# A change to a kernel

A Trainium2 kernel in raw Bass. Each change is traced through the code before it is run; then its result is given, and at the end why.

## The inputs

From the reference program:

~~~python
kernel_name = 'mk_adaln_d1_jaxref_r8_c58ec4'
~~~

The reference program's inputs, by name, type and shape:

~~~text
L0_attn_x: float32 [8, 512, 128]
L0_attn_wq: float32 [1024, 128]
L0_attn_wk: float32 [1024, 128]
L0_attn_wv: float32 [1024, 128]
L0_attn_wo: float32 [128, 1024]
L0_ffn_g_shared: float32 [128]
L0_ffn_W1_s: float32 [2, 128, 512]
L0_ffn_b1_s: float32 [2, 512]
L0_ffn_W2_s: float32 [2, 512, 128]
L0_ffn_b2_s: float32 [2, 128]
L0_ffn_g_routed: float32 [128]
L0_ffn_W1_r: float32 [8, 128, 512]
L0_ffn_b1_r: float32 [8, 512]
L0_ffn_W2_r: float32 [8, 512, 128]
L0_ffn_b2_r: float32 [8, 128]
L0_ffn_centroids: float32 [128, 8]
L0_c: float32 [8, 128]
L0_wmod: float32 [128, 768]
~~~

## The kernel

This version passes the check below. Parts that the changes do not touch are left out, as marked.

~~~python
from contextlib import ExitStack
import concourse.bass as bass
from concourse import mybir
F32 = mybir.dt.float32
F32R = mybir.dt.float32r
ACT = mybir.ActivationFunctionType
ALU = mybir.AluOpType
AX = mybir.AxisListType
ds = bass.ds
P = 128
BATCH, SEQ, C = 8, 512, 128
HEADS, DH = 16, 64
CHUNKS = HEADS
GT = SEQ // HEADS
NPOS = GT * CHUNKS
QUADS = BATCH * SEQ // P
GQ = P // GT
QB = SEQ // P
IT = NPOS // P
KQ = GQ * IT
PAIR = 2
KN = PAIR * KQ
GN = PAIR * GQ
E_S, E_R, HID = 2, 8, 512
E = E_S + E_R
HT = HID // P
EPS_LN = 1e-5
EPS_RMS = float(2.0 ** -23)
NEG = -1.0
TOPK = 2
RING_S, RING_T, RING_P = 2, 2, 4
STEPS = QUADS // PAIR
T_LAG = 3
QK_AT, V_AT = (0, 4, 8, 12), (2, 5, 9, 11)
Y_AT = (13, 15)
PV_LAG = 10
FN, PN = 4 * PAIR, GN // 2
RING_G, RING_O = 4, 3
class Count:
    def __init__(self, eng, n):
        self.eng, self.n = eng, n
    def __call__(self, sem, per, count):
        if isinstance(self.n, int):
            if self.n * per + count > 0:
                self.eng.wait_ge(sem, self.n * per + count)
        else:
            self.eng.wait_ge(sem, self.n * per + count)
def chain(eng, sem):
    seen = [0]
    def link(ins):
        seen[0] += 1
        ins.then_inc(sem, 1)
        eng.wait_ge(sem, seen[0])
    return link
def prepare(nc, t, dram):
    with ExitStack() as ctx:
        sem = lambda name: ctx.enter_context(nc.semaphore(name))
        sb = lambda name, shape, dt=F32: ctx.enter_context(nc.sbuf_tensor(name, shape, dt))
# ... lines 59 to 61 left out
        modB_copied, var_ready, std_ready, z_ready, zT_done, hT_ready = map(
            sem, ("modB_copied", "var_ready", "std_ready", "z_ready", "zT_done", "hT_ready"))
# ... lines 64 to 69 left out
        pmod = ctx.enter_context(nc.psum_tensor("pmod", [P, 2, 512], F32))
        pT = ctx.enter_context(nc.psum_tensor("pT", [P, 2, 512], F32))
        pm = ctx.enter_context(nc.psum_tensor("pm", [P, 2, BATCH], F32))
        block = ctx.enter_context(nc.Block())
        @block.sync
        def _(sp):
            sp.dma_start(cT[:], dram["cT"]).then_inc(loaded_c, 16)
            sp.dma_start(wmod[:], dram["wmod"]).then_inc(loaded_c, 16)
            sp.dma_start(t["x"][:], dram["x"].rearrange("(q p) c -> p q c", p=P)).then_inc(loaded_x, 16)
            for name in ("wq", "wk", "wv", "wo"):
                sp.dma_start(t[name][:], dram[name + "T"]).then_inc(loaded_w, 16)
            sp.wait_ge(loaded_w, 4 * 16)
            sp.wait_ge(loaded_x, 16)
        @block.gpsimd
        def _(pool):
            link = chain(pool, pchain)
            link(pool.memset(t["ident"][:], 0.0))
            pool.affine_select(out=t["ident"][:], in_=t["ident"][:], compare_op=ALU.not_equal, fill=1.0,
                               base=0, pattern=[[-1, P]], channel_multiplier=1).then_inc(ident_ready, 1)
            link(pool.memset(t["hT"][:, QUADS:QUADS + 2, :], 0.0))
        @block.scalar
        def _(act):
            act.wait_ge(loaded_c, 32)
            act.activation(ec[:], cT[:], ACT.Exp, scale=NEG).then_inc(exp_c, 1)
            for b in range(BATCH):
                act.wait_ge(modB_done, b + 1)
                act.activation(t["modB"][:, :, b, :], pmod[:, b % 2, :].rearrange("p (k c) -> p k c", c=C),
                               ACT.Copy).then_inc(modB_copied, 1)
            act.wait_ge(var_ready, 1)
            act.activation(t["rstd"][:], t["var"][:], ACT.Sqrt).then_inc(std_ready, 1)
        @block.tensor
        def _(pe):
            pe.wait_ge(silu_ready, 1)
            for k in range(2):
                mm = pe.matmul(pm[:, k, :], wmod[:, k * C:(k + 1) * C], sc[:], start=True, stop=True)
            mm.then_inc(modT_done, 1)
            pe.wait_ge(silu_ready, 2)
            for b in range(BATCH):
                if b >= 2:
                    pe.wait_ge(modB_copied, b - 1)
                pe.matmul(pmod[:, b % 2, :], scB[:, b, :], wmod[:, 2 * C:6 * C], start=True,
                          stop=True).then_inc(modB_done, 1)
            pe.wait_ge(ident_ready, 1)
            for b in range(BATCH):
                pe.wait_ge(z_ready, b + 1)
                if b >= 2:
                    pe.wait_ge(hT_ready, b - 1)
                for q in range(QB):
                    mm = pe.transpose(pT[:, b % 2, q * P:(q + 1) * P], z[:, b % 2, q, :], t["ident"][:])
                mm.then_inc(zT_done, 1)
        @block.vector
        def _(dve):
            link = chain(dve, dchain)
            dve.wait_ge(exp_c, 1)
            link(dve.tensor_scalar(ec[:], ec[:], 1.0, None, ALU.add))
            link(dve.reciprocal(ec[:], ec[:]))
            dve.tensor_tensor(sc[:], ec[:], cT[:], ALU.mult).then_inc(silu_ready, 1)
            dve.wait_ge(silu_ready, 1)
            dve.tensor_copy(scB[:], sc[:].unsqueeze(2).to_broadcast([P, BATCH, P])).then_inc(silu_ready, 1)
            dve.wait_ge(loaded_x, 16)
            layernorm_stats(dve, link, t)
            dve.tensor_scalar(t["var"][:], t["var"][:], EPS_LN, None, ALU.add).then_inc(var_ready, 1)
            dve.wait_ge(modT_done, 1)
            link(dve.tensor_copy(t["saT"][:], pm[:, 0, :]))
            link(dve.tensor_scalar(t["caT"][:], pm[:, 1, :], 1.0, None, ALU.add))
            dve.wait_ge(std_ready, 1)
            link(dve.reciprocal(t["rstd"][:], t["rstd"][:]))
            for b in range(BATCH + 1):
                if b < BATCH:
                    if b >= 2:
                        dve.wait_ge(zT_done, b - 1)
                    for q in range(QB):
                        k = b * QB + q
                        ins = dve.tensor_scalar(z[:, b % 2, q, :], t["x"][:, k, :], t["mean"][:, k:k + 1],
                                                t["rstd"][:, k:k + 1], ALU.subtract, ALU.mult)
                    ins.then_inc(z_ready, 1)
                if b >= 1:
                    dve.wait_ge(zT_done, b)
                    dve.tensor_scalar(t["hT"][:, (b - 1) * QB:b * QB, :].rearrange("p q c -> p (q c)"),
                                      pT[:, (b - 1) % 2, :], t["caT"][:, b - 1:b], t["saT"][:, b - 1:b],
                                      ALU.mult, ALU.add).then_inc(hT_ready, 1)
            dve.wait_ge(loaded_w, 4 * 16)
            link(dve.tensor_scalar(t["wq"][:], t["wq"][:], float(DH) ** -0.5, None, ALU.mult))
            dve.wait_ge(modB_copied, BATCH)
            for k in (0, 3):
                g = t["modB"][:, k, :, :]
                link(dve.tensor_scalar(gsign[:], g, 0.0, 2.0, ALU.is_ge, ALU.mult))
                link(dve.tensor_scalar(gsign[:], gsign[:], -1.0, None, ALU.add))
                link(dve.tensor_tensor(g, g, gsign[:], ALU.mult))
                link(dve.tensor_scalar(g, g, 0.25, None, ALU.max))
                link(dve.tensor_tensor(g, g, gsign[:], ALU.mult))
            link(dve.tensor_scalar(t["modB"][:, 2, :, :], t["modB"][:, 2, :, :], 1.0, None, ALU.add))
def layernorm_stats(dve, link, t):
    st = t["stats"]
    for q in range(QUADS):
        ins = dve.bn_stats(st[:, q, :], t["x"][:, q, :])
    link(ins)
    me, m2e, mo, m2o = (st[:, :, k] for k in (1, 2, 4, 5))
    link(dve.tensor_tensor(t["mean"][:], me, mo, ALU.add))
    link(dve.tensor_tensor(t["var"][:], me, mo, ALU.subtract))
    link(dve.tensor_scalar(t["mean"][:], t["mean"][:], 0.5, None, ALU.mult))
    link(dve.scalar_tensor_tensor(out=t["var"][:], in0=t["var"][:], scalar=C / 4.0, in1=t["var"][:],
                                  op0=ALU.mult, op1=ALU.mult))
    link(dve.tensor_tensor(t["var"][:], t["var"][:], m2e, ALU.add))
    link(dve.tensor_tensor(t["var"][:], t["var"][:], m2o, ALU.add))
    link(dve.tensor_scalar(t["var"][:], t["var"][:], 1.0 / C, None, ALU.mult))
def attend(nc, t):
    with ExitStack() as ctx:
        sem = lambda name: ctx.enter_context(nc.semaphore(name))
        sb = lambda name, shape, dt=F32: ctx.enter_context(nc.sbuf_tensor(name, shape, dt))
        psum = lambda name, n: ctx.enter_context(nc.psum_tensor(name, [P, n, 512], F32))
# ... lines 181 to 188 left out
        Q = sb("Q", [P, 2, GQ, NPOS], F32R)
        KH = sb("KH", [P, 2, GQ, NPOS], F32R)
        KL = sb("KL", [P, 2, GQ, NPOS], F32R)
        V = sb("V", [P, 2, GQ, IT, DH])
        prob = sb("prob", [P, RING_P, NPOS])
        PT = sb("PT", [P, GQ, IT, NPOS])
        O = sb("O", [P, CHUNKS // 2, P])
# ... lines 196 to 199 left out
        hT, ident = t["hT"], t["ident"]
        HALF = (slice(0, DH), slice(DH, P))
        def within(n, per, index):
            return not isinstance(n, int) or 0 <= n * per + index < STEPS * per
        def fill_of(k):
            return 4 * (k // KQ + 1) + QK_AT.index(k % KQ)
# ... lines 206 to 279 left out
        def by_group(rows):
            return ps_qk[rows, 0, :].rearrange("p (c g t) -> p c g t", c=4, g=GQ)
        def into_groups(buf, rows, par, half, odd):
            v = buf[rows, par, :, :].rearrange("p g (c o t) -> p o c g t", o=2, t=GT)
            return v[:, odd, 4 * half:4 * half + 4]
# ... lines 285 to 388 left out
        block = ctx.enter_context(nc.Block())
        @block.sync
        def _(sp):
            copy_keys(sp, -1, 1)
            with sp.Fori(0, STEPS) as n:
                for quad in range(PAIR):
                    copy_keys(sp, n, quad)
            sp.wait_ge(k_copied, 64 * (QUADS + 1))
        @block.tensor
        def _(pe):
            for k in range(KQ, KN):
                project(pe, -1, k)
            steps(pe, pe_tile)
            for k in range(KQ + 1):
                pe_tile(pe, STEPS, k)
        @block.scalar
        def _(act):
            for k in range(KQ, KN):
                act_project(act, -1, k)
            steps(act, act_tile)
            for k in range(KQ + 1):
                act_tile(act, STEPS, k)
        @block.vector
        def _(dve):
            for k in range(KQ, KN):
                dve_project(dve, -1, k)
            steps(dve, dve_tile)
            for k in range(KQ + 1):
                dve_tile(dve, STEPS, k)
        @block.gpsimd
        def _(pool):
            for quad in range(2):
                pool.tensor_copy(hq[:, quad, :], hT[:, quad, :]).then_inc(hq_ready, 1)
            steps(pool, pool_tile)
def route(nc, t, dram):
    with ExitStack() as ctx:
        sem = lambda name: ctx.enter_context(nc.semaphore(name))
        sb = lambda name, shape, dt=F32: ctx.enter_context(nc.sbuf_tensor(name, shape, dt))
        (w1_loaded, w_loaded, lower_ready, var_ready, std_ready, u_ready, ms_ready, mse_ready, rms_ready, un_ready,
         tr_done, uT_ready, unT_ready, logit_done, logit_ready, expl) = map(
            sem, ("w1_loaded", "w_loaded", "lower_ready", "var_ready2", "std_ready2", "u_ready", "ms_ready", "mse_ready",
# ... lines 430 to 433 left out
        un = sb("un", [P, 2, QB, C])
# ... lines 435 to 437 left out
        lower = sb("lower", [P, E_R, E_R])
        gt_, eq = sb("gt_", [P, QUADS, E_R, E_R]), sb("eq", [P, QUADS, E_R, E_R])
        rank, ssum = sb("rank", [P, QUADS, E_R]), sb("ssum", [P, QUADS])
        p_u = ctx.enter_context(nc.psum_tensor("p_u", [P, 2, 512], F32))
        p_n = ctx.enter_context(nc.psum_tensor("p_n", [P, 2, 512], F32))
        p_l = ctx.enter_context(nc.psum_tensor("p_l", [P, 2, 512], F32))
        block = ctx.enter_context(nc.Block())
        x, y = t["x"], t["hT"]
        @block.sync
        def _(sp):
            for name in ("cent", "g2"):
                sp.dma_start(t[name][:], dram[name]).then_inc(w_loaded, 16)
            for e in range(E_S):
                sp.dma_start(t["w1"][:, e, :], dram["w1s"][e]).then_inc(w1_loaded, 16)
                sp.dma_start(t["w2"][:, e, :, :], dram["w2s"][e].rearrange("(h p) c -> p h c", p=P)).then_inc(w_loaded, 16)
            for e in range(E_R):
                sp.dma_start(t["w1"][:, E_S + e, :], dram["w1r"][e]).then_inc(w1_loaded, 16)
                sp.dma_start(t["w2"][:, E_S + e, :, :], dram["w2r"][e].rearrange("(h p) c -> p h c", p=P)).then_inc(w_loaded, 16)
            sp.dma_start(t["b1"][:, 0:E_S * HT], dram["b1s"]).then_inc(w_loaded, 16)
            sp.dma_start(t["b1"][:, E_S * HT:], dram["b1r"]).then_inc(w_loaded, 16)
            sp.dma_start(t["b2"][0:E_S, :], dram["b2s"]).then_inc(w_loaded, 16)
            sp.dma_start(t["b2"][E_S:E, :], dram["b2r"]).then_inc(w_loaded, 16)
            sp.wait_ge(w_loaded, 16 * (6 + E))
        @block.gpsimd
        def _(pool):
            link = chain(pool, pchain)
            link(pool.memset(lower[:], 1.0))
            pool.affine_select(out=lower[:], in_=lower[:], compare_op=ALU.is_gt, fill=0.0, base=0,
                               pattern=[[1, E_R], [-1, E_R]], channel_multiplier=0).then_inc(lower_ready, 1)
        @block.scalar
        def _(act):
            act.wait_ge(var_ready, 1)
            act.activation(t["rstd"][:], t["var"][:], ACT.Sqrt).then_inc(std_ready, 1)
            for k in range(QUADS):
                if k % QB == 0:
                    act.wait_ge(u_ready, k // QB + 1)
                if k >= 2:
                    act.wait_ge(ms_ready, k - 1)
                act.activation(sq[:, k % 2, :], t["u"][:, k, :], ACT.Square, accum_out=ms[:, k:k + 1]).then_inc(ms_ready, 1)
            act.wait_ge(mse_ready, 1)
            act.activation(rr[:], rr[:], ACT.Sqrt).then_inc(rms_ready, 1)
            for b in range(BATCH + 1):
                if b < BATCH:
                    act.wait_ge(tr_done, b + 1)
                    if b >= 2:
                        act.wait_ge(logit_done, b - 1)
                    act.activation(uT[:, b % 2, :], p_u[:, b % 2, :], ACT.Copy).then_inc(uT_ready, 1)
                if b >= 1:
                    act.wait_ge(logit_done, b)
                    act.activation(logit[:, (b - 1) * QB:b * QB, :],
                                   p_l[:, (b - 1) % 2, 0:QB * E_R].rearrange("p (q e) -> p q e", e=E_R),
                                   ACT.Copy).then_inc(logit_ready, 1)
            act.wait_ge(logit_ready, BATCH)
            act.activation(logit[:], logit[:], ACT.Exp, scale=NEG).then_inc(expl, 1)
        @block.tensor
        def _(pe):
            pe.wait_ge(w_loaded, 16 * (6 + E))
            for b in range(BATCH + 1):
                if b < BATCH:
                    pe.wait_ge(un_ready, b + 1)
                    if b >= 2:
                        pe.wait_ge(uT_ready, b - 1)
                        pe.wait_ge(unT_ready, b - 1)
                    for q in range(QB):
                        pe.transpose(p_u[:, b % 2, q * P:(q + 1) * P], t["u"][:, b * QB + q, :], t["ident"][:])
                        mm = pe.transpose(p_n[:, b % 2, q * P:(q + 1) * P], un[:, b % 2, q, :], t["ident"][:])
                    mm.then_inc(tr_done, 1)
                if b >= 1:
                    pe.wait_ge(uT_ready, b)
                    if b >= 3:
                        pe.wait_ge(logit_ready, b - 2)
                    for q in range(QB):
                        mm = pe.matmul(p_l[:, (b - 1) % 2, q * E_R:(q + 1) * E_R], uT[:, (b - 1) % 2, q * P:(q + 1) * P],
                                       t["cent"][:], start=True, stop=True)
                    mm.then_inc(logit_done, 1)
        @block.vector
        def _(dve):
            link = chain(dve, dchain)
            def spread(k, b):
                return t["modB"][:, k, b, :].unsqueeze(1).to_broadcast([P, QB, C])
# ... lines 518 to 524 left out
            link(ins)
            layernorm_stats(dve, link, t)
            dve.tensor_scalar(t["var"][:], t["var"][:], EPS_LN, None, ALU.add).then_inc(var_ready, 1)
            dve.wait_ge(std_ready, 1)
            link(dve.reciprocal(t["rstd"][:], t["rstd"][:]))
            for b in range(BATCH):
# ... lines 531 to 541 left out
            for b in range(BATCH + 1):
                if b < BATCH:
                    if b >= 2:
                        dve.wait_ge(tr_done, b - 1)
                    for k in range(b * QB, (b + 1) * QB):
                        ins = dve.tensor_scalar(un[:, b % 2, k % QB, :], t["u"][:, k, :], rr[:, k:k + 1], None, ALU.mult)
                    ins.then_inc(un_ready, 1)
                if b >= 1:
                    dve.wait_ge(tr_done, b)
                    dve.tensor_copy(t["unT"][:, (b - 1) * 512:b * 512], p_n[:, (b - 1) % 2, :]).then_inc(unT_ready, 1)
            dve.wait_ge(w1_loaded, 16 * E)
            dve.wait_ge(w_loaded, 16 * (6 + E))
            link(dve.tensor_scalar(t["w1"][:, 0:E_S, :], t["w1"][:, 0:E_S, :], t["g2"][:, 0:1], None, ALU.mult))
            link(dve.tensor_scalar(t["w1"][:, E_S:E, :], t["w1"][:, E_S:E, :], t["g2"][:, 1:2], None, ALU.mult))
# ... lines 556 to 573 left out
            link(dve.memset(t["gate"][:, :, 0:E_S], 1.0))
            link(dve.tensor_tensor(t["gate"][:, :, E_S:E], rank[:], ssum[:].unsqueeze(2).to_broadcast([P, QUADS, E_R]),
                                   ALU.mult))
def mix(nc, t, dram):
    with ExitStack() as ctx:
        sem = lambda name: ctx.enter_context(nc.semaphore(name))
        sb = lambda name, shape, dt=F32: ctx.enter_context(nc.sbuf_tensor(name, shape, dt))
        h_done, g_ready, w2_done, out_taken, gq_ready, gT_done, gT_ready, acc_ready, res_ready, stored = map(
            sem, ("h_done", "g_ready", "w2_done", "out_taken", "gq_ready", "gT_done", "gT_ready", "acc_ready",
                  "res_ready", "stored"))
        G = sb("G", [P, RING_G, 512])
        acc = sb("acc", [P, QB, C])
        res = sb("res", [P, QB, C])
        gq = sb("gq", [P, QB, E])
        gT = sb("gT", [E, QB, P])
        p_h = ctx.enter_context(nc.psum_tensor("p_h", [P, RING_G, 512], F32))
        p_o = ctx.enter_context(nc.psum_tensor("p_o", [P, RING_O, 512], F32))
        p_g = ctx.enter_context(nc.psum_tensor("p_g", [P, 512], F32))
        block = ctx.enter_context(nc.Block())
        units = [(e, h) for e in range(E) for h in range(HT)]
        U = len(units)
        SUMS = 1 + E_R
        sum_of = lambda e: max(0, e - E_S + 1)
        closes = lambda u: units[u][1] == HT - 1 and units[u][0] >= E_S - 1
        @block.gpsimd
        def _(pool):
            with pool.Fori(0, BATCH) as b:
                pool.wait_ge(gT_done, b + 1)
                pool.tensor_copy(gq[:], t["gate"][:, ds(b * QB, QB), :]).then_inc(gq_ready, 1)
        @block.tensor
        def _(pe):
            pe.sem_inc(w2_done, RING_G)
            pe.sem_inc(gT_done, 1)
            with pe.Fori(0, BATCH) as b:
                pe.wait_ge(gq_ready, b + 1)
                for q in range(QB):
                    mm = pe.transpose(p_g[0:E, q * P:(q + 1) * P], gq[:, q, :], t["ident"][:])
                mm.then_inc(gT_done, 1)
                def second(u):
                    e, h = units[u]
                    s = sum_of(e)
                    first = h == 0 and e in (0, *range(E_S, E))
                    if first:
                        pe.wait_ge(out_taken, b * SUMS + s + 1)
                    if u == 0:
                        pe.wait_ge(gT_ready, b + 1)
                        for q in range(QB):
                            pe.matmul(p_o[:, s % RING_O, q * P:(q + 1) * P], gT[:, q, :], t["b2"][:], start=(q == 0),
                                      stop=False, skip_group_check=True)
                    pe.wait_ge(g_ready, b * U + u + 1)
                    for q in range(QB):
                        mm = pe.matmul(p_o[:, s % RING_O, q * P:(q + 1) * P], G[:, u % RING_G, q * P:(q + 1) * P],
                                       t["w2"][:, e, h, :], start=(first and q == 0 and u > 0), stop=closes(u),
                                       skip_group_check=True)
                    mm.then_inc(w2_done, 1)
                for u in range(U + 1):
                    if u < U:
                        e, h = units[u]
                        pe.matmul(p_h[:, u % RING_G, :], t["w1"][:, e, h * P:(h + 1) * P],
                                  t["unT"][:, ds(b * 512, 512)], start=True, stop=True).then_inc(h_done, 1)
                    if u >= 1:
                        second(u - 1)
        @block.scalar
        def _(act):
            with act.Fori(0, BATCH) as b:
                for u in range(U):
                    act.wait_ge(w2_done, b * U + u + 1)
                    act.wait_ge(h_done, b * U + u + 1)
                    act.activation(G[:, u % RING_G, :], p_h[:, u % RING_G, :], ACT.Gelu,
                                   bias=t["b1"][:, u:u + 1]).then_inc(g_ready, 1)
        @block.vector
        def _(dve):
            dve.sem_inc(out_taken, RING_O)
            with dve.Fori(0, BATCH) as b:
                dve.wait_ge(gT_done, b + 2)
                dve.tensor_copy(gT[:].rearrange("e q p -> e (q p)"), p_g[0:E, :]).then_inc(gT_ready, 1)
                for s in range(SUMS):
                    last = (E_S + s) * HT
                    if s:
                        dve.wait_ge(acc_ready, b * SUMS + s)
                    dve.wait_ge(w2_done, b * U + last + RING_G)
                    bank = p_o[:, s % RING_O, :].rearrange("p (q c) -> p q c", c=C)
                    if s == 0:
                        ins = dve.tensor_tensor(acc[:], bank, t["u"][:, ds(b * QB, QB), :], ALU.add)
                    else:
                        for q in range(QB):
                            gate = t["gate"][:].rearrange("p q e -> p (q e)")[:, ds(b * (QB * E) + q * E + E_S + s - 1, 1)]
                            ins = dve.scalar_tensor_tensor(out=acc[:, q, :], in0=bank[:, q, :], scalar=gate,
                                                           in1=acc[:, q, :], op0=ALU.mult, op1=ALU.add)
                    ins.then_inc(acc_ready, 1)
                    dve.wait_ge(acc_ready, b * SUMS + s + 1)
                    dve.sem_inc(out_taken, 1)
                dve.wait_ge(stored, b * 16 + 16)
                dve.tensor_tensor(res[:], acc[:], t["modB"][:, 3, ds(b, 1), :].to_broadcast([P, QB, C]),
                                  ALU.mult).then_inc(res_ready, 1)
                dve.wait_ge(res_ready, b * 2 + 1)
                dve.tensor_tensor(res[:], res[:], t["x"][:, ds(b * QB, QB), :], ALU.add).then_inc(res_ready, 1)
        @block.sync
        def _(sp):
            sp.sem_inc(stored, 16)
            out = dram["out"].rearrange("(b q p) c -> b p q c", q=QB, p=P)
            with sp.Fori(0, BATCH) as b:
                sp.wait_ge(res_ready, b * 2 + 2)
                sp.dma_start(out[ds(b, 1)].rearrange("b p q c -> (b p) q c"), res[:]).then_inc(stored, 16)
            sp.wait_ge(stored, 16 * (BATCH + 1))
def program(nc, dram):
    with ExitStack() as ctx:
        t = {}
        def keep(name, shape, dt=F32):
            t[name] = ctx.enter_context(nc.sbuf_tensor("t_" + name, shape, dt))
# ... lines 684 to 692 left out
        with ExitStack() as first:
            for name in ("wq", "wk", "wv", "wo"):
                t[name] = first.enter_context(nc.sbuf_tensor("t_" + name, [P, CHUNKS * DH], F32))
# ... lines 696 to 698 left out
        keep("unT", [P, QUADS * P])
        keep("w1", [P, E, HID])
        keep("w2", [P, E, HT, C])
        keep("b1", [P, E * HT])
        keep("b2", [E, C])
        keep("cent", [P, E_R])
        keep("g2", [P, 2])
        keep("gate", [P, QUADS, E])
        route(nc, t, dram)
        mix(nc, t, dram)
def kernel(L0_attn_x, L0_attn_wq, L0_attn_wk, L0_attn_wv, L0_attn_wo, L0_ffn_g_shared, L0_ffn_W1_s, L0_ffn_b1_s,
           L0_ffn_W2_s, L0_ffn_b2_s, L0_ffn_g_routed, L0_ffn_W1_r, L0_ffn_b1_r, L0_ffn_W2_r, L0_ffn_b2_r,
           L0_ffn_centroids, L0_c, L0_wmod):
    import numpy as np
    import concourse.bacc as bacc
    from concourse.bass_utils import run_bass_kernel_spmd
    a = lambda v: np.asarray(v)
    arrays = {
        "x": a(L0_attn_x).reshape(BATCH * SEQ, C),
        "wqT": a(L0_attn_wq).T, "wkT": a(L0_attn_wk).T, "wvT": a(L0_attn_wv).T,
        "woT": a(L0_attn_wo).T.reshape(CHUNKS // 2, P, C).transpose(1, 0, 2).reshape(P, CHUNKS // 2 * C),
        "cT": a(L0_c).T, "wmod": a(L0_wmod),
        "g2": np.stack([a(L0_ffn_g_shared), a(L0_ffn_g_routed)], axis=1),
        "w1s": a(L0_ffn_W1_s), "w2s": a(L0_ffn_W2_s), "w1r": a(L0_ffn_W1_r), "w2r": a(L0_ffn_W2_r),
        "b1s": a(L0_ffn_b1_s).reshape(E_S * HT, P).T, "b1r": a(L0_ffn_b1_r).reshape(E_R * HT, P).T,
        "b2s": a(L0_ffn_b2_s), "b2r": a(L0_ffn_b2_r), "cent": a(L0_ffn_centroids),
    }
    arrays = {k + "_dram": np.ascontiguousarray(v) for k, v in arrays.items()}
    nc = bacc.Bacc("TRN2", target_bir_lowering=False, num_devices=1)
    dram = {k[:-5]: nc.dram_tensor(k, v.shape, F32, kind="ExternalInput").ap() for k, v in arrays.items()}
    dram["out"] = nc.dram_tensor("out_dram", (BATCH * SEQ, C), F32, kind="ExternalOutput").ap()
    program(nc, dram)
    r = run_bass_kernel_spmd(nc, [arrays], core_ids=[0])
    return r.results[0]["out_dram"].reshape(BATCH, SEQ, C)
~~~

## The check

Each version is built for the chip and then run in the instruction-level simulator with its race detector on. The run must end, and the outputs must be finite and agree with the reference within bounds. A version can fail by a data race, a semaphore race, a deadlock, NaN or inf, wrong values, a read of memory that it has not written, or a refusal by the build. The simulator fills memory that was never written with NaN and refuses most reads of bytes that still belong to an earlier tile.

## Change 1, to the kernel above

~~~diff
--- before.py
+++ after.py
@@ -3,6 +3,7 @@
 from concourse import mybir
 F32 = mybir.dt.float32
 F32R = mybir.dt.float32r
+BF16 = mybir.dt.bfloat16
 ACT = mybir.ActivationFunctionType
 ALU = mybir.AluOpType
 AX = mybir.AxisListType
@@ -35,7 +36,8 @@
 Y_AT = (13, 15)
 PV_LAG = 10
 FN, PN = 4 * PAIR, GN // 2
-RING_G, RING_O = 4, 3
+RING_H, RING_G, RING_Y, RING_W = 2, 4, 3, 4
+W2_LAG, Y_LAG, SEL, BACK = 2, 3, 2, 8
 class Count:
     def __init__(self, eng, n):
         self.eng, self.n = eng, n
@@ -424,9 +426,9 @@
     with ExitStack() as ctx:
         sem = lambda name: ctx.enter_context(nc.semaphore(name))
         sb = lambda name, shape, dt=F32: ctx.enter_context(nc.sbuf_tensor(name, shape, dt))
-        (w1_loaded, w_loaded, lower_ready, var_ready, std_ready, u_ready, ms_ready, mse_ready, rms_ready, un_ready,
+        (small_loaded, y_used, x_ready, unT_hi, lower_ready, var_ready, std_ready, u_ready, ms_ready, mse_ready, rms_ready, un_ready,
          tr_done, uT_ready, unT_ready, logit_done, logit_ready, expl) = map(
-            sem, ("w1_loaded", "w_loaded", "lower_ready", "var_ready2", "std_ready2", "u_ready", "ms_ready", "mse_ready",
+            sem, ("small_loaded", "y_used", "x_ready", "unT_hi", "lower_ready", "var_ready2", "std_ready2", "u_ready", "ms_ready", "mse_ready",
                   "rms_ready", "un_ready", "tr_done", "uT_ready", "unT_ready", "logit_done", "logit_ready", "expl"))
         dchain, pchain = sem("dve_chain_c"), sem("pool_chain_c")
         z = sb("z2", [P, 2, QB, C])
@@ -435,8 +437,9 @@
         ms, rr = sb("ms", [P, QUADS]), sb("rr", [P, QUADS])
         uT = sb("uT", [P, 2, 512])
         logit = sb("logit", [P, QUADS, E_R])
-        lower = sb("lower", [P, E_R, E_R])
-        gt_, eq = sb("gt_", [P, QUADS, E_R, E_R]), sb("eq", [P, QUADS, E_R, E_R])
+        lower = sb("lower", [P, E_R, E_R], BF16)
+        gt_, eq = sb("gt_", [P, QUADS, E_R, E_R], BF16), sb("eq", [P, QUADS, E_R, E_R], BF16)
+        gu = sb("gu", [P, QB, C])
         rank, ssum = sb("rank", [P, QUADS, E_R]), sb("ssum", [P, QUADS])
         p_u = ctx.enter_context(nc.psum_tensor("p_u", [P, 2, 512], F32))
         p_n = ctx.enter_context(nc.psum_tensor("p_n", [P, 2, 512], F32))
@@ -445,25 +448,27 @@
         x, y = t["x"], t["hT"]
         @block.sync
         def _(sp):
-            for name in ("cent", "g2"):
-                sp.dma_start(t[name][:], dram[name]).then_inc(w_loaded, 16)
-            for e in range(E_S):
-                sp.dma_start(t["w1"][:, e, :], dram["w1s"][e]).then_inc(w1_loaded, 16)
-                sp.dma_start(t["w2"][:, e, :, :], dram["w2s"][e].rearrange("(h p) c -> p h c", p=P)).then_inc(w_loaded, 16)
-            for e in range(E_R):
-                sp.dma_start(t["w1"][:, E_S + e, :], dram["w1r"][e]).then_inc(w1_loaded, 16)
-                sp.dma_start(t["w2"][:, E_S + e, :, :], dram["w2r"][e].rearrange("(h p) c -> p h c", p=P)).then_inc(w_loaded, 16)
-            sp.dma_start(t["b1"][:, 0:E_S * HT], dram["b1s"]).then_inc(w_loaded, 16)
-            sp.dma_start(t["b1"][:, E_S * HT:], dram["b1r"]).then_inc(w_loaded, 16)
-            sp.dma_start(t["b2"][0:E_S, :], dram["b2s"]).then_inc(w_loaded, 16)
-            sp.dma_start(t["b2"][E_S:E, :], dram["b2r"]).then_inc(w_loaded, 16)
-            sp.wait_ge(w_loaded, 16 * (6 + E))
+            for name in ("cent", "g2", "b1", "b2T"):
+                sp.dma_start(t[name][:], dram[name]).then_inc(small_loaded, 16)
+            sp.wait_ge(y_used, 1)
+            for e in range(RING_W):
+                load_expert(sp, t, dram, e)
+            sp.wait_ge(small_loaded, 4 * 16)
         @block.gpsimd
         def _(pool):
             link = chain(pool, pchain)
             link(pool.memset(lower[:], 1.0))
             pool.affine_select(out=lower[:], in_=lower[:], compare_op=ALU.is_gt, fill=0.0, base=0,
                                pattern=[[1, E_R], [-1, E_R]], channel_multiplier=0).then_inc(lower_ready, 1)
+            for b in range(BATCH):
+                sl = slice(b * QB, (b + 1) * QB)
+                pool.wait_ge(u_ready, b + 1)
+                if b:
+                    pool.wait_ge(x_ready, 2 * b)
+                gb = t["modB"][:, 3, b, :].unsqueeze(1).to_broadcast([P, QB, C])
+                pool.tensor_tensor(gu[:], t["u"][:, sl, :], gb, ALU.mult).then_inc(x_ready, 1)
+                pool.wait_ge(x_ready, 2 * b + 1)
+                pool.tensor_tensor(x[:, sl, :], x[:, sl, :], gu[:], ALU.add).then_inc(x_ready, 1)
         @block.scalar
         def _(act):
             act.wait_ge(var_ready, 1)
@@ -481,6 +486,7 @@
                     act.wait_ge(tr_done, b + 1)
                     if b >= 2:
                         act.wait_ge(logit_done, b - 1)
+                    act.activation(t["unH"][:, b * 512:(b + 1) * 512], p_n[:, b % 2, :], ACT.Copy).then_inc(unT_hi, 1)
                     act.activation(uT[:, b % 2, :], p_u[:, b % 2, :], ACT.Copy).then_inc(uT_ready, 1)
                 if b >= 1:
                     act.wait_ge(logit_done, b)
@@ -491,7 +497,7 @@
             act.activation(logit[:], logit[:], ACT.Exp, scale=NEG).then_inc(expl, 1)
         @block.tensor
         def _(pe):
-            pe.wait_ge(w_loaded, 16 * (6 + E))
+            pe.wait_ge(small_loaded, 4 * 16)
             for b in range(BATCH + 1):
                 if b < BATCH:
                     pe.wait_ge(un_ready, b + 1)
@@ -522,7 +528,8 @@
             for b in range(BATCH):
                 sl = slice(b * QB, (b + 1) * QB)
                 ins = dve.tensor_tensor(x[:, sl, :], x[:, sl, :], y[:, sl, :], ALU.add)
-            link(ins)
+            ins.then_inc(y_used, 1)
+            dve.wait_ge(y_used, 1)
             layernorm_stats(dve, link, t)
             dve.tensor_scalar(t["var"][:], t["var"][:], EPS_LN, None, ALU.add).then_inc(var_ready, 1)
             dve.wait_ge(std_ready, 1)
@@ -547,12 +554,10 @@
                         ins = dve.tensor_scalar(un[:, b % 2, k % QB, :], t["u"][:, k, :], rr[:, k:k + 1], None, ALU.mult)
                     ins.then_inc(un_ready, 1)
                 if b >= 1:
-                    dve.wait_ge(tr_done, b)
-                    dve.tensor_copy(t["unT"][:, (b - 1) * 512:b * 512], p_n[:, (b - 1) % 2, :]).then_inc(unT_ready, 1)
-            dve.wait_ge(w1_loaded, 16 * E)
-            dve.wait_ge(w_loaded, 16 * (6 + E))
-            link(dve.tensor_scalar(t["w1"][:, 0:E_S, :], t["w1"][:, 0:E_S, :], t["g2"][:, 0:1], None, ALU.mult))
-            link(dve.tensor_scalar(t["w1"][:, E_S:E, :], t["w1"][:, E_S:E, :], t["g2"][:, 1:2], None, ALU.mult))
+                    dve.wait_ge(unT_hi, b)
+                    cols = slice((b - 1) * 512, b * 512)
+                    dve.tensor_tensor(t["unL"][:, cols], p_n[:, (b - 1) % 2, :], t["unH"][:, cols],
+                                      ALU.subtract).then_inc(unT_ready, 1)
             dve.wait_ge(expl, 1)
             score = logit
             link(dve.tensor_scalar(score[:], score[:], 1.0, None, ALU.add))
@@ -571,111 +576,238 @@
             link(dve.tensor_reduce(rank[:], gt_[:], AX.X, ALU.add))
             link(dve.scalar_tensor_tensor(out=rank[:], in0=rank[:], scalar=TOPK - 0.5, in1=score[:], op0=ALU.is_lt,
                                           op1=ALU.mult))
-            link(dve.memset(t["gate"][:, :, 0:E_S], 1.0))
-            link(dve.tensor_tensor(t["gate"][:, :, E_S:E], rank[:], ssum[:].unsqueeze(2).to_broadcast([P, QUADS, E_R]),
+            link(dve.tensor_tensor(t["gate"][:], rank[:], ssum[:].unsqueeze(2).to_broadcast([P, QUADS, E_R]),
                                    ALU.mult))
+def load_expert(sp, t, dram, e):
+    w1, w2, i = (dram["w1s"], dram["w2s"], e) if e < E_S else (dram["w1r"], dram["w2r"], e - E_S)
+    raw = t["hT"][:].rearrange("p q c -> p (q c)")[:, 2 * (e % RING_W) * HID:2 * (e % RING_W + 1) * HID]
+    sp.dma_start(raw[:, 0:HID], w1[i]).then_inc(t["w_loaded"], 16)
+    sp.dma_start(raw[:, HID:].rearrange("p (h c) -> p h c", h=HT), w2[i].rearrange("(h p) c -> p h c", p=P)
+                 ).then_inc(t["w_loaded"], 16)
 def mix(nc, t, dram):
     with ExitStack() as ctx:
         sem = lambda name: ctx.enter_context(nc.semaphore(name))
         sb = lambda name, shape, dt=F32: ctx.enter_context(nc.sbuf_tensor(name, shape, dt))
-        h_done, g_ready, w2_done, out_taken, gq_ready, gT_done, gT_ready, acc_ready, res_ready, stored = map(
-            sem, ("h_done", "g_ready", "w2_done", "out_taken", "gq_ready", "gT_done", "gT_ready", "acc_ready",
-                  "res_ready", "stored"))
-        G = sb("G", [P, RING_G, 512])
-        acc = sb("acc", [P, QB, C])
+        h_done, g_ready, g_hi, g_lo, w2_done = map(sem, ("h_done", "g_ready", "g_hi", "g_lo", "w2_done"))
+        y_gated, acc_done, gate_done, gate_out = sem("y_gated"), sem("acc_done"), sem("gate_done"), sem("gate_out")
+        gq_ready, gT_done, gT_hi, gT_lo, back_done, res_ready, stored = map(
+            sem, ("gq_ready", "gT_done", "gT_hi", "gT_lo", "back_done", "res_ready", "stored"))
+        w_scaled, w_hi, w_lo, sel_ready = sem("w_scaled"), sem("w_hi"), sem("w_lo"), sem("sel_ready")
+        GH, GL = sb("GH", [P, RING_G, 512], F32R), sb("GL", [P, RING_G, 512], F32R)
         res = sb("res", [P, QB, C])
-        gq = sb("gq", [P, QB, E])
-        gT = sb("gT", [E, QB, P])
-        p_h = ctx.enter_context(nc.psum_tensor("p_h", [P, RING_G, 512], F32))
-        p_o = ctx.enter_context(nc.psum_tensor("p_o", [P, RING_O, 512], F32))
-        p_g = ctx.enter_context(nc.psum_tensor("p_g", [P, 512], F32))
-        block = ctx.enter_context(nc.Block())
+        gq = sb("gq", [P, QB, E_R])
+        gT = sb("gT", [P, 512], F32R)
+        sel = sb("sel", [P, E_R, P], F32R)
+        LOW = 32
+        room = t["u"][:].rearrange("p q c -> p (q c)").rearrange("p (k n) -> p k n", n=512)
+        G, acc, part = room[:, 0:RING_G, :], room[:, RING_G, :], room[:, RING_G + 1:RING_G + 4, :]
+        psum = lambda name, n: ctx.enter_context(nc.psum_tensor(name, [P, n, 512], F32))
+        p_h, p_y, p_g, p_t = psum("p_h", RING_H), psum("p_y", RING_Y), psum("p_g", 2), psum("p_t", 1)
+        raw = t["hT"][:].rearrange("p q c -> p (q c)")
         units = [(e, h) for e in range(E) for h in range(HT)]
         U = len(units)
         SUMS = 1 + E_R
         sum_of = lambda e: max(0, e - E_S + 1)
-        closes = lambda u: units[u][1] == HT - 1 and units[u][0] >= E_S - 1
+        end_of = lambda s: (E_S + s) * HT - 1
+        def within(n, per, index):
+            return not isinstance(n, int) or 0 <= n * per + index < BATCH * per
+        def raw_of(e):
+            w = raw[:, 2 * (e % RING_W) * HID:2 * (e % RING_W + 1) * HID]
+            return w[:, 0:HID], w[:, HID:]
+        def sum_at(u, lag):
+            v = u - lag
+            for s in range(SUMS):
+                for back in (0, 1):
+                    if end_of(s) - back * U == v:
+                        return s - back * SUMS
+            return None
+        def pe_unit(pe, n, u):
+            cnt = Count(pe, n)
+            if within(n, U, u):
+                e, h = units[u]
+                if isinstance(n, int) and n == 0 and h == 0:
+                    pe.wait_ge(w_lo, 2 * (e + 1))
+                cnt(g_ready, U, u - RING_H + 1)
+                w = slice(h * P, (h + 1) * P)
+                for w1, un in (("w1H", "unH"), ("w1H", "unL"), ("w1L", "unH")):
+                    mm = pe.matmul(p_h[:, u % RING_H, :], t[w1][:, e, w], t[un][:, ds(n * 512, 512)],
+                                   start=(w1 == "w1H" and un == "unH"), stop=(w1 == "w1L"))
+                mm.then_inc(h_done, 1)
+                if u == 1:
+                    cnt(gq_ready, 1, 1)
+                    cnt(res_ready, 2, -2)
+                    for q in range(QB):
+                        mm = pe.transpose(p_t[0:E_R, 0, q * P:(q + 1) * P], gq[:, q, :], t["ident"][:])
+                    mm.then_inc(gT_done, 1)
+                s = sum_of(e)
+                if s and u == end_of(s) - SEL:
+                    if s == 1:
+                        cnt(gT_lo, 1, 1)
+                        if isinstance(n, int) and n == 0:
+                            pe.wait_ge(sel_ready, 2)
+                    cnt(gate_out, E_R, s - 2)
+                    pe.matmul(p_g[:, s % 2, :], sel[:, s - 1, :], gT[:], start=True, stop=True).then_inc(gate_done, 1)
+            v = u - W2_LAG
+            if within(n, U, v):
+                e, h = units[v % U]
+                s = sum_of(e)
+                first = (e, h) == (0, 0) or (s and h == 0)
+                closes = v % U == end_of(s)
+                if first:
+                    cnt(y_gated, SUMS, s - RING_Y + 1 if v >= 0 else s - SUMS - RING_Y + 1)
+                cnt(g_lo, U, v + 1)
+                for i, (w2, g) in enumerate((("w2H", GH), ("w2H", GL), ("w2L", GH))):
+                    mm = pe.matmul(p_y[:, s % RING_Y, :], t[w2][:, e, h * P:(h + 1) * P], g[:, v % RING_G, :],
+                                   start=bool(first and i == 0), stop=bool(closes and i == 2))
+                mm.then_inc(w2_done, 1)
+            if u == BACK and within(n, 1, -1):
+                cnt(acc_done, E_R, 0)
+                cnt(gT_lo, 1, 1 if within(n, U, u) else 0)
+                for q in range(QB):
+                    mm = pe.transpose(p_t[:, 0, q * P:(q + 1) * P], acc[:, q * P:(q + 1) * P], t["ident"][:])
+                mm.then_inc(back_done, 1)
+        def act_weights(act, e):
+            act.wait_ge(w_scaled, e + 1)
+            act.activation(t["w1H"][:, e, :], raw_of(e)[0], ACT.Copy).then_inc(w_hi, 1)
+            act.wait_ge(t["w_loaded"], 32 * (e + 1))
+            act.activation(t["w2H"][:, e, :], raw_of(e)[1], ACT.Copy).then_inc(w_hi, 1)
+        def act_unit(act, n, u):
+            cnt = Count(act, n)
+            if within(n, U, u):
+                cnt(h_done, U, u + 1)
+                cnt(g_lo, U, u - RING_G + 1)
+                act.activation(G[:, u % RING_G, :], p_h[:, u % RING_H, :], ACT.Gelu,
+                               bias=t["b1"][:, u:u + 1]).then_inc(g_ready, 1)
+                cnt(w2_done, U, u - RING_G + 1)
+                cnt(g_ready, U, u + 1)
+                act.activation(GH[:, u % RING_G, :], G[:, u % RING_G, :], ACT.Copy).then_inc(g_hi, 1)
+                if u == 2:
+                    cnt(gT_done, 1, 1)
+                    cnt(gate_done, E_R, 0)
+                    act.activation(gT[0:E_R, :], p_t[0:E_R, 0, :], ACT.Copy).then_inc(gT_hi, 1)
+        def dve_weights(dve, e):
+            for k, (hi, lo) in enumerate((("w1H", "w1L"), ("w2H", "w2L"))):
+                dve.wait_ge(w_hi, 2 * e + k + 1)
+                dve.tensor_tensor(t[lo][:, e, :], raw_of(e)[k], t[hi][:, e, :], ALU.subtract).then_inc(w_lo, 1)
+        def part_free(cnt, si):
+            before = si - 3
+            block, s = before // SUMS, before % SUMS
+            cnt(acc_done, E_R, block * E_R + max(s, 1))
+        def dve_unit(dve, n, u):
+            cnt = Count(dve, n)
+            if within(n, U, u):
+                cnt(g_hi, U, u + 1)
+                dve.tensor_tensor(GL[:, u % RING_G, :], G[:, u % RING_G, :], GH[:, u % RING_G, :],
+                                  ALU.subtract).then_inc(g_lo, 1)
+                if u == 3:
+                    cnt(gT_hi, 1, 1)
+                    dve.tensor_tensor(gT[LOW:LOW + E_R, :], p_t[0:E_R, 0, :], gT[0:E_R, :],
+                                      ALU.subtract).then_inc(gT_lo, 1)
+            si = sum_at(u, Y_LAG - 1)
+            if si is not None and si % SUMS and within(n, SUMS, si):
+                s = si % SUMS
+                i = s - (0 if si > 0 else E_R)
+                cnt(gate_done, E_R, i)
+                part_free(cnt, si)
+                dve.tensor_copy(part[:, s % 3, :], p_g[:, s % 2, :]).then_inc(gate_out, 1)
+            si = sum_at(u, Y_LAG)
+            if si is not None and within(n, SUMS, si):
+                s = si % SUMS
+                cnt(w2_done, U, end_of(s) + 1 - (U if si < 0 else 0))
+                out, y = part[:, s % 3, :], p_y[:, s % RING_Y, :]
+                if s == 0:
+                    part_free(cnt, si)
+                    ins = dve.tensor_scalar(out, y, t["b2T"][:, 0:1], t["b2T"][:, 1:2], ALU.add, ALU.add)
+                else:
+                    cnt(gate_out, E_R, s - (0 if si > 0 else E_R))
+                    ins = dve.scalar_tensor_tensor(out=out, in0=y, scalar=t["b2T"][:, E_S + s - 1:E_S + s],
+                                                   in1=out, op0=ALU.add, op1=ALU.mult)
+                ins.then_inc(y_gated, 1)
+            if u == BACK + 1 and within(n, 1, -1):
+                cnt(back_done, 1, 0)
+                cnt(stored, 16, -16)
+                dve.tensor_tensor(res[:], p_t[:, 0, :].rearrange("p (q c) -> p q c", c=C),
+                                  t["modB"][:, 3, ds(n - 1, 1), :].to_broadcast([P, QB, C]), ALU.mult
+                                  ).then_inc(res_ready, 1)
+                cnt(res_ready, 2, -1)
+                dve.tensor_tensor(res[:], res[:], t["x"][:, ds((n - 1) * QB, QB), :], ALU.add).then_inc(res_ready, 1)
+        def pool_step(pool, n):
+            cnt = Count(pool, n)
+            if within(n, 1, 0):
+                cnt(gT_done, 1, 0)
+                pool.tensor_copy(gq[:], t["gate"][:, ds(n * QB, QB), :]).then_inc(gq_ready, 1)
+                for s in range(1, SUMS):
+                    cnt(y_gated, SUMS, s + 1)
+                    if s == 1:
+                        cnt(back_done, 1, 0)
+                        pool.tensor_tensor(acc, part[:, 0, :], part[:, 1, :], ALU.add).then_inc(acc_done, 1)
+                    else:
+                        cnt(acc_done, E_R, s - 1)
+                        pool.tensor_tensor(acc, acc, part[:, s % 3, :], ALU.add).then_inc(acc_done, 1)
+        block = ctx.enter_context(nc.Block())
         @block.gpsimd
         def _(pool):
-            with pool.Fori(0, BATCH) as b:
-                pool.wait_ge(gT_done, b + 1)
-                pool.tensor_copy(gq[:], t["gate"][:, ds(b * QB, QB), :]).then_inc(gq_ready, 1)
+            for e in range(E):
+                pool.wait_ge(t["w_loaded"], 32 * (e + 1))
+                k = 0 if e < E_S else 1
+                pool.tensor_scalar(raw_of(e)[0], raw_of(e)[0], t["g2"][:, k:k + 1], 1.0, ALU.mult,
+                                   ALU.mult).then_inc(w_scaled, 1)
+                if e == 0:
+                    pool.tensor_copy(gq[:], t["gate"][:, 0:QB, :]).then_inc(gq_ready, 1)
+            for s in range(1, SUMS):
+                pool.wait_ge(y_gated, s + 1)
+                if s > 1:
+                    pool.wait_ge(acc_done, s - 1)
+                first = part[:, 0, :] if s == 1 else acc
+                pool.tensor_tensor(acc, first, part[:, s % 3, :], ALU.add).then_inc(acc_done, 1)
+            with pool.Fori(1, BATCH) as n:
+                pool_step(pool, n)
         @block.tensor
         def _(pe):
-            pe.sem_inc(w2_done, RING_G)
-            pe.sem_inc(gT_done, 1)
-            with pe.Fori(0, BATCH) as b:
-                pe.wait_ge(gq_ready, b + 1)
-                for q in range(QB):
-                    mm = pe.transpose(p_g[0:E, q * P:(q + 1) * P], gq[:, q, :], t["ident"][:])
-                mm.then_inc(gT_done, 1)
-                def second(u):
-                    e, h = units[u]
-                    s = sum_of(e)
-                    first = h == 0 and e in (0, *range(E_S, E))
-                    if first:
-                        pe.wait_ge(out_taken, b * SUMS + s + 1)
-                    if u == 0:
-                        pe.wait_ge(gT_ready, b + 1)
-                        for q in range(QB):
-                            pe.matmul(p_o[:, s % RING_O, q * P:(q + 1) * P], gT[:, q, :], t["b2"][:], start=(q == 0),
-                                      stop=False, skip_group_check=True)
-                    pe.wait_ge(g_ready, b * U + u + 1)
-                    for q in range(QB):
-                        mm = pe.matmul(p_o[:, s % RING_O, q * P:(q + 1) * P], G[:, u % RING_G, q * P:(q + 1) * P],
-                                       t["w2"][:, e, h, :], start=(first and q == 0 and u > 0), stop=closes(u),
-                                       skip_group_check=True)
-                    mm.then_inc(w2_done, 1)
-                for u in range(U + 1):
-                    if u < U:
-                        e, h = units[u]
-                        pe.matmul(p_h[:, u % RING_G, :], t["w1"][:, e, h * P:(h + 1) * P],
-                                  t["unT"][:, ds(b * 512, 512)], start=True, stop=True).then_inc(h_done, 1)
-                    if u >= 1:
-                        second(u - 1)
+            for u in range(U):
+                pe_unit(pe, 0, u)
+            with pe.Fori(1, BATCH) as n:
+                for u in range(U):
+                    pe_unit(pe, n, u)
+            for u in range(BACK + 1):
+                pe_unit(pe, BATCH, u)
         @block.scalar
         def _(act):
-            with act.Fori(0, BATCH) as b:
+            act_weights(act, 0)
+            for u in range(U):
+                if u % HT == 1 and u // HT + 1 < E:
+                    act_weights(act, u // HT + 1)
+                act_unit(act, 0, u)
+            with act.Fori(1, BATCH) as n:
                 for u in range(U):
-                    act.wait_ge(w2_done, b * U + u + 1)
-                    act.wait_ge(h_done, b * U + u + 1)
-                    act.activation(G[:, u % RING_G, :], p_h[:, u % RING_G, :], ACT.Gelu,
-                                   bias=t["b1"][:, u:u + 1]).then_inc(g_ready, 1)
+                    act_unit(act, n, u)
         @block.vector
         def _(dve):
-            dve.sem_inc(out_taken, RING_O)
-            with dve.Fori(0, BATCH) as b:
-                dve.wait_ge(gT_done, b + 2)
-                dve.tensor_copy(gT[:].rearrange("e q p -> e (q p)"), p_g[0:E, :]).then_inc(gT_ready, 1)
-                for s in range(SUMS):
-                    last = (E_S + s) * HT
-                    if s:
-                        dve.wait_ge(acc_ready, b * SUMS + s)
-                    dve.wait_ge(w2_done, b * U + last + RING_G)
-                    bank = p_o[:, s % RING_O, :].rearrange("p (q c) -> p q c", c=C)
-                    if s == 0:
-                        ins = dve.tensor_tensor(acc[:], bank, t["u"][:, ds(b * QB, QB), :], ALU.add)
-                    else:
-                        for q in range(QB):
-                            gate = t["gate"][:].rearrange("p q e -> p (q e)")[:, ds(b * (QB * E) + q * E + E_S + s - 1, 1)]
-                            ins = dve.scalar_tensor_tensor(out=acc[:, q, :], in0=bank[:, q, :], scalar=gate,
-                                                           in1=acc[:, q, :], op0=ALU.mult, op1=ALU.add)
-                    ins.then_inc(acc_ready, 1)
-                    dve.wait_ge(acc_ready, b * SUMS + s + 1)
-                    dve.sem_inc(out_taken, 1)
-                dve.wait_ge(stored, b * 16 + 16)
-                dve.tensor_tensor(res[:], acc[:], t["modB"][:, 3, ds(b, 1), :].to_broadcast([P, QB, C]),
-                                  ALU.mult).then_inc(res_ready, 1)
-                dve.wait_ge(res_ready, b * 2 + 1)
-                dve.tensor_tensor(res[:], res[:], t["x"][:, ds(b * QB, QB), :], ALU.add).then_inc(res_ready, 1)
+            zero = t["x"][:, 0:QB, :]
+            dve_weights(dve, 0)
+            dve.tensor_scalar(gT[:], raw[:, 0:512], 0.0, None, ALU.mult).then_inc(sel_ready, 1)
+            dve.tensor_tensor(sel[:], t["ident"][:, 0:E_R].unsqueeze(2).to_broadcast([P, E_R, P]),
+                              t["ident"][:, LOW:LOW + E_R].unsqueeze(2).to_broadcast([P, E_R, P]),
+                              ALU.add).then_inc(sel_ready, 1)
+            for u in range(U):
+                if u % HT == 1 and u // HT + 1 < E:
+                    dve_weights(dve, u // HT + 1)
+                dve_unit(dve, 0, u)
+            with dve.Fori(1, BATCH) as n:
+                for u in range(U):
+                    dve_unit(dve, n, u)
+            for u in range(BACK + 2):
+                dve_unit(dve, BATCH, u)
         @block.sync
         def _(sp):
-            sp.sem_inc(stored, 16)
+            for e in range(RING_W, E):
+                sp.wait_ge(w_lo, 2 * (e - RING_W + 1))
+                load_expert(sp, t, dram, e)
             out = dram["out"].rearrange("(b q p) c -> b p q c", q=QB, p=P)
             with sp.Fori(0, BATCH) as b:
                 sp.wait_ge(res_ready, b * 2 + 2)
                 sp.dma_start(out[ds(b, 1)].rearrange("b p q c -> (b p) q c"), res[:]).then_inc(stored, 16)
-            sp.wait_ge(stored, 16 * (BATCH + 1))
+            sp.wait_ge(stored, 16 * BATCH)
 def program(nc, dram):
     with ExitStack() as ctx:
         t = {}
@@ -696,14 +828,16 @@
             prepare(nc, t, dram)
             attend(nc, t)
         keep("u", [P, QUADS, C])
-        keep("unT", [P, QUADS * P])
-        keep("w1", [P, E, HID])
-        keep("w2", [P, E, HT, C])
+        for name in ("unH", "unL"):
+            keep(name, [P, QUADS * P], F32R)
+        for name in ("w1H", "w1L", "w2H", "w2L"):
+            keep(name, [P, E, HID], F32R)
         keep("b1", [P, E * HT])
-        keep("b2", [E, C])
+        keep("b2T", [P, E])
         keep("cent", [P, E_R])
         keep("g2", [P, 2])
-        keep("gate", [P, QUADS, E])
+        keep("gate", [P, QUADS, E_R])
+        t["w_loaded"] = ctx.enter_context(nc.semaphore("w_loaded"))
         route(nc, t, dram)
         mix(nc, t, dram)
 def kernel(L0_attn_x, L0_attn_wq, L0_attn_wk, L0_attn_wv, L0_attn_wo, L0_ffn_g_shared, L0_ffn_W1_s, L0_ffn_b1_s,
@@ -720,8 +854,8 @@
         "cT": a(L0_c).T, "wmod": a(L0_wmod),
         "g2": np.stack([a(L0_ffn_g_shared), a(L0_ffn_g_routed)], axis=1),
         "w1s": a(L0_ffn_W1_s), "w2s": a(L0_ffn_W2_s), "w1r": a(L0_ffn_W1_r), "w2r": a(L0_ffn_W2_r),
-        "b1s": a(L0_ffn_b1_s).reshape(E_S * HT, P).T, "b1r": a(L0_ffn_b1_r).reshape(E_R * HT, P).T,
-        "b2s": a(L0_ffn_b2_s), "b2r": a(L0_ffn_b2_r), "cent": a(L0_ffn_centroids),
+        "b1": np.concatenate([a(L0_ffn_b1_s), a(L0_ffn_b1_r)]).reshape(E * HT, P).T,
+        "b2T": np.concatenate([a(L0_ffn_b2_s), a(L0_ffn_b2_r)]).T, "cent": a(L0_ffn_centroids),
     }
     arrays = {k + "_dram": np.ascontiguousarray(v) for k, v in arrays.items()}
     nc = bacc.Bacc("TRN2", target_bir_lowering=False, num_devices=1)
~~~

### Trace

1. Hunks in order.
- Constants: `BF16`, `RING_H, RING_G, RING_Y, RING_W = 2, 4, 3, 4`, and the lags.
- Route semaphores and tiles: `small_loaded`, `y_used`, `x_ready`, `unT_hi`; `lower`, `gt_`, `eq` become bf16; `gu` is added.
- Route SP: four small loads, then `load_expert` for experts 0 to 3 into `t["hT"]`.
- Route Pool: adds the gated `u` into `x`, using `gu`.
- Route ACT and DVE: `unH` and `unL` replace `unT`; the `w1` scaling is removed.
- Gate: shrinks to `E_R` columns.
- `mix`: rewritten. `G`, `acc`, `part` alias `t["u"]`, and raw weights sit in `t["hT"]`. New tiles are `GH`, `GL`, `sel`, and `gT` is reshaped; PSUM tiles are `p_h`, `p_y`, `p_g`, `p_t`.
- `program` and `kernel`: new keeps, a `w_loaded` semaphore, and host-side `b1` and `b2T`.

2. Space. `t["u"]` holds 32*128 = 4096 floats, which is eight slots of 512: `G` 0-3, `acc` 4, `part` 5-7. Raw weights use 4*1024 = 4096 floats of `hT`, whose visible slice up to `QUADS + 2` gives at least 4352. PSUM in mix is 2+3+2+1 = 8 banks. SBUF as printed: `x` 16384, `hT` 17408, `modB` 16384, `u` 16384, `unH`/`unL` 32768, four weight tiles 81920, small keeps near 3000; mix adds `GH`/`GL` 16384, `res` 2048, `gq` 128, `gT` 2048, `sel` 4096. That is about 208,950 bytes against about 212,800. Some keeps and route tiles are left out, so an exact total cannot be formed; the printed part does not overflow.

3. `load_expert` in route overwrites `y`. SP has `sp.wait_ge(y_used, 1)`, and DVE puts `ins.then_inc(y_used, 1)` on the last of the adds that read `y`. The printed reads of `y` come before that on DVE. Closed for the printed lines.

4. Route's Pool update of `x`. Does it overlap the layernorm reads of `x`? It waits `u_ready` b+1, while `layernorm_stats` precedes the loop that presumably signals it; those lines are partly left out. `gu` reuse waits `x_ready` 2*b, and the second operation waits 2*b+1. `unL` reads `p_n` after `unT_hi`, so ACT and DVE do not meet in that bank. PE's next write to it waits `unT_ready` b-1, which follows both readers.

5. `w_loaded` carries all expert DMAs. Eight of them (experts 0 to 3) are in flight from SP on one semaphore, and Pool waits `32 * (e + 1)`, so 32 for expert 0. The Trainium skill, on DMA, says a partial count on a semaphore shared by DMAs in flight can be filled by engine completions of a later DMA. Route's last SP wait covers `small_loaded` only. Whether the block's end drains the rest is not printed. This remains a possible semaphore fault.

6. Reload of raw slot 0. SP in mix, e = 4:
`sp.wait_ge(w_lo, 2 * (e - RING_W + 1))` is a wait for 2. Then `load_expert` writes `raw[:, 0:1024]`. What else reads slot 0? Pool's scaling, ACT's two copies and DVE's two subtractions all precede `w_lo` = 2 through `w_scaled` and `w_hi`.
DVE, however, runs:
`dve_weights(dve, 0)`
`dve.tensor_scalar(gT[:], raw[:, 0:512], 0.0, None, ALU.mult).then_inc(sel_ready, 1)`
The second `w_lo` increment belongs to `dve_weights(dve, 0)`, and the read of `raw[:, 0:512]` comes after it. SP may pass at 2 and start expert 4's `w1` DMA onto exactly `raw[:, 0:512]` while this instruction reads. Does SP wait for `sel_ready`? Only PE does: `pe.wait_ge(sel_ready, 2)`. Nothing orders this read with the DMA write. The result is multiplied by zero, so values stay harmless for finite bytes, but two accesses to the same SBUF bytes are unordered. `zero = t["x"][:, 0:QB, :]` is set up and never used, so it does not help.

7. `gT` rows 0-7. DVE's zeroing writes all of `gT`; ACT at u = 2 writes `gT[0:E_R, :]`. Does any wait order ACT behind the zeroing? At u = 2 ACT has waited `h_done` 3, `g_ready`, `gT_done` 1, `w_scaled`, `w_loaded`. `cnt(g_lo, U, u - RING_G + 1)` is 2-4+1 = -1, so no wait; the `w2_done` count is likewise -1. PE behind `h_done` 3 waited `w_lo` 2, which precedes the zeroing, and `g_ready` 1, from ACT. `gT_done` comes from PE at u = 1, which waited `gq_ready` from Pool. None passes through `sel_ready` or `g_lo`. This is a second unordered pair, write against write. DVE's own low half at u = 3 waits `gT_hi` and is ordered against ACT's write.

8. Deadlock check over trip 0. Pool finishes all ten scalings before its first `acc`. Expert 9 needs `w_lo` 12, from `dve_weights(dve, 5)` at DVE u = 17. DVE first blocks on `acc_done` for si = 3: `end_of(3)` is 19, the gate copy falls at u = 21, and it needs `acc_done` 1. 17 comes before 21, so Pool can proceed. PE at v = 16 (s = 3) needs `y_gated` 1, produced at DVE u = 10 after `w2_done` 8. No cycle appears.

9. Later trips. At n = 1, the previous block's last sum is si = -1, at v = -1, DVE u = 2; `w2_done` needs 40 at n = 1, which is U. `back_done` at u = 8 waits `acc_done` 8, and DVE's `res` at u = 9 waits `stored` 0 for the first block. The epilogue `range(BACK + 2)` reaches u = 9. SP's final wait is 16*8.

10. Operand rules. `sel` adds two slices of `ident`, giving ones at partitions e and 32+e, which match `gT` rows 0-7 and 32-39; the other rows are zeroed. Pool touches SBUF only. The fp32r operands are written by engine instructions into F32R tiles. Outputs starting at partition 32 keep a quadrant start. `part` reuse waits on `acc_done` through `part_free`. The printed lines show no refusal.

11. Weighing. The missing order in step 6 holds on every schedule: expert 4's DMA onto raw slot 0 against the DVE read for `gT`. Step 7 adds a second pair. Step 5 is a rival that could surface earlier as a semaphore race, though it depends on how in-flight DMAs on one queue are judged. The forecast is a data race, with a semaphore race as the alternative.

Verdict before the run: it fails with a data race (chance of passing: 8 in 100).

### Result

The version failed with a semaphore race.

~~~text
SemaphoreRace: Pool (I-3498) waits for semaphore $137 w_loaded >= 32, which can be met by SP (I-2950) (incremented it to 16), SP (I-2951) (incremented it to 32) and also by SP (I-2956) (incremented it to 112), SP (I-2957) (incremented it to 128): on hardware the wait may pass after either.
~~~

## Trying a fix

Step 5 found this fault: Pool's `w_loaded` wait for 32 is expert 0's, SP's 16 and 32 are its two loads, 112 and 128 expert 3's. A repair needs one semaphore per raw slot. Steps 6 and 7 hold too and are mended alongside.

~~~diff
--- before.py
+++ after.py
@@ -582,7 +582,7 @@
     w1, w2, i = (dram["w1s"], dram["w2s"], e) if e < E_S else (dram["w1r"], dram["w2r"], e - E_S)
     raw = t["hT"][:].rearrange("p q c -> p (q c)")[:, 2 * (e % RING_W) * HID:2 * (e % RING_W + 1) * HID]
-    sp.dma_start(raw[:, 0:HID], w1[i]).then_inc(t["w_loaded"], 16)
+    sp.dma_start(raw[:, 0:HID], w1[i]).then_inc(t["w_loaded"][e % RING_W], 16)
     sp.dma_start(raw[:, HID:].rearrange("p (h c) -> p h c", h=HT), w2[i].rearrange("(h p) c -> p h c", p=P)
-                 ).then_inc(t["w_loaded"], 16)
+                 ).then_inc(t["w_loaded"][e % RING_W], 16)
 def mix(nc, t, dram):
     with ExitStack() as ctx:
@@ -670,5 +670,5 @@
             act.wait_ge(w_scaled, e + 1)
             act.activation(t["w1H"][:, e, :], raw_of(e)[0], ACT.Copy).then_inc(w_hi, 1)
-            act.wait_ge(t["w_loaded"], 32 * (e + 1))
+            act.wait_ge(t["w_loaded"][e % RING_W], 32 * (e // RING_W + 1))
             act.activation(t["w2H"][:, e, :], raw_of(e)[1], ACT.Copy).then_inc(w_hi, 1)
         def act_unit(act, n, u):
@@ -685,4 +685,6 @@
                     cnt(gT_done, 1, 1)
                     cnt(gate_done, E_R, 0)
+                    if isinstance(n, int) and n == 0:
+                        act.wait_ge(sel_ready, 1)
                     act.activation(gT[0:E_R, :], p_t[0:E_R, 0, :], ACT.Copy).then_inc(gT_hi, 1)
         def dve_weights(dve, e):
@@ -749,5 +751,5 @@
         def _(pool):
             for e in range(E):
-                pool.wait_ge(t["w_loaded"], 32 * (e + 1))
+                pool.wait_ge(t["w_loaded"][e % RING_W], 32 * (e // RING_W + 1))
                 k = 0 if e < E_S else 1
                 pool.tensor_scalar(raw_of(e)[0], raw_of(e)[0], t["g2"][:, k:k + 1], 1.0, ALU.mult,
@@ -784,7 +786,7 @@
         @block.vector
         def _(dve):
-            zero = t["x"][:, 0:QB, :]
+            zero = t["x"][:, 0:QB, :].rearrange("p q c -> p (q c)")
             dve_weights(dve, 0)
-            dve.tensor_scalar(gT[:], raw[:, 0:512], 0.0, None, ALU.mult).then_inc(sel_ready, 1)
+            dve.tensor_scalar(gT[:], zero, 0.0, None, ALU.mult).then_inc(sel_ready, 1)
             dve.tensor_tensor(sel[:], t["ident"][:, 0:E_R].unsqueeze(2).to_broadcast([P, E_R, P]),
                               t["ident"][:, LOW:LOW + E_R].unsqueeze(2).to_broadcast([P, E_R, P]),
@@ -838,5 +840,5 @@
         keep("g2", [P, 2])
         keep("gate", [P, QUADS, E_R])
-        t["w_loaded"] = ctx.enter_context(nc.semaphore("w_loaded"))
+        t["w_loaded"] = [ctx.enter_context(nc.semaphore("w_loaded%d" % k)) for k in range(RING_W)]
         route(nc, t, dram)
         mix(nc, t, dram)
~~~

Each slot semaphore now has only one expert's two loads in flight, and the reload follows both waits through `w_scaled`, `w_hi` and `w_lo`. Zeroing reads `t["x"]`, which mix never writes, and ACT waits for it; DVE reaches it needing only expert 0's copies, so no cycle arises. Three more semaphores are the added cost. The left-out lines, the SBUF total and the numerics of the split operands remain the main risk. Chance of passing: 77 in 100.

The patched version deadlocked.

~~~text
DeadlockException: Deadlock detected!
simulate(): machine quiescent with 6 timeline(s) still parked — deadlock:
  Core 0: DVE waits for ACT, ACT waits for PE, PE waits for PL, PL waits for DVE.
  The program has branches, so an instruction said to be still to come may never run.
  Core 0: DVE is stuck at I-5284 (TensorTensor, kernel.py:702): g_hi (Sem163) is 42 and must be >= 43. ACT I-4765 (Activation, kernel.py:683) adds 1 on each pass of its loop, and ACT is stuck in that loop at I-4780; 39 more instructions would add to it.
  Core 0: ACT is stuck at I-4780 (RegisterAlu, just before kernel.py:679): h_done (Sem161) is 42 and must be >= 43. PE I-3985 (Matmult, kernel.py:633) adds 1 on each pass of its loop, and PE is stuck in that loop at I-5627; 39 more instructions would add to it.
[cut]
~~~

### A second try, on top of the first

The first fault is gone; the run now shows a deadlock it hid. In trip n = 1, DVE stands at u = 2 for `g_hi` 43 and ACT for `h_done` 43. The message is cut before PE's and Pool's counts. By the code, PE has issued 42 and waits at u = 1 for `gq_ready` 2. Pool copies that `gq` only after the last sum of block 0, which needs `y_gated` 9. That sum ends at unit 39, and `Y_LAG` 3 puts it at DVE's u = 2, behind `g_hi` 43. Change 1's `if u == 1:` in `pe_unit` sets this off. PE must pass its u = 2 first, so the transposes go to u = 3 and the `gT` copies to 4 and 5. Copying `gq` earlier in Pool's loop would need a bound on the last block.

~~~diff
--- before.py
+++ after.py
@@ -634,5 +634,5 @@
                                    start=(w1 == "w1H" and un == "unH"), stop=(w1 == "w1L"))
                 mm.then_inc(h_done, 1)
-                if u == 1:
+                if u == 3:
                     cnt(gq_ready, 1, 1)
                     cnt(res_ready, 2, -2)
@@ -682,5 +682,5 @@
                 cnt(g_ready, U, u + 1)
                 act.activation(GH[:, u % RING_G, :], G[:, u % RING_G, :], ACT.Copy).then_inc(g_hi, 1)
-                if u == 2:
+                if u == 4:
                     cnt(gT_done, 1, 1)
                     cnt(gate_done, E_R, 0)
@@ -702,5 +702,5 @@
                 dve.tensor_tensor(GL[:, u % RING_G, :], G[:, u % RING_G, :], GH[:, u % RING_G, :],
                                   ALU.subtract).then_inc(g_lo, 1)
-                if u == 3:
+                if u == 5:
                     cnt(gT_hi, 1, 1)
                     dve.tensor_tensor(gT[LOW:LOW + E_R, :], p_t[0:E_R, 0, :], gT[0:E_R, :],
~~~

PE now issues `h_done` 43 and the last `w2_done` of block 0 before it needs Pool, so DVE reaches `y_gated` 9 and Pool frees `gq`. The low half of `gT` at u = 5 still precedes the back transposes at u = 8 and the first gate matmul at u = 9, and the waits on `p_t` and `gT` keep their counts. Races in later trips and the numerics, not reached before, are what could still fail. Chance of passing: 82 in 100.

The patched version passed the check.

The pass confirms the per-slot counts and the later `gT` steps together; the patched version was not run on a chip. It cures both reported faults and keeps the whole change, giving up two units of slack before the gate matmul. The mends for steps 6 and 7 were never tested alone, so no run proves them needed. "would need a bound on the last block" is too strong: `gate` padded by `QB` positions, with the padding written, should also do. "A repair needs one semaphore per raw slot" is too strong as well: starting each expert's loads only after the full wait for the previous expert's would keep one semaphore sound. And Pool does not free `gq` after `y_gated` 9: PE's `gT_done` does, and Pool then fills it for block 1.

## Why change 1 failed

The Trainium skill's DMA page decides the first fault: DMAs in flight finish independently, so a partial count on a semaphore they share does not show which of them landed. A semaphore per in-flight slot does, and a wait for the full total shows that all have. Before the change, `route` waited only for totals, `16 * E` and `16 * (6 + E)`. On a chip, Pool or ACT could read raw weights that have not landed (not run). For the second: where an engine's wait depends, even through other engines, on work of its own, it must issue that work before the wait.

The trace in hindsight. Step 5 quoted the right wait and rule, then left it "possible"; step 11 ranked it below step 6, saying it "depends on how in-flight DMAs on one queue are judged". The skill already denies completion order there, and eight increments of 16 against a wait for 32 settled it.

Step 8's "No cycle appears" covers trip 0 only, and step 9 missed the deadlock in the next trip. It checked the count `w2_done` 40 but not what PE waits for before issuing it: at n = 1, u = 1, `cnt(gq_ready, 1, 1)` stands ahead of the `w2` matmuls for v = -1. Even with these issued, DVE's u = 2 would still need PE's u = 2. The patched version moves the transposes behind both.

Steps 6 and 7 hold by the code, but neither run that failed reported them: the first stopped at another race, and the second already had them mended.

To carry over. When a wait counts only some of the loads on a semaphore, check whether other DMAs in flight can fill each partial count. Where a loop is software-pipelined, follow each wait into the next trip, placing it against the previous trip's leftover work on the same engine and on the engines it waits for.
